# A change to a kernel

A Trainium2 kernel in raw Bass. Each change is traced through the code before it is run; then its result is given, and at the end why.

## The inputs

The reference program's inputs, by name, type and shape:

~~~text
x: float32 [4096, 256]
adj: float32 [4096, 4096]
L0_gnn_W: float32 [256, 256]
L0_gnn_b: float32 [256]
L1_gnn_W: float32 [256, 256]
~~~

## The kernel

This version passes the check below. Parts that the changes do not touch are left out, as marked.

~~~python
from contextlib import ExitStack
import concourse.bass as bass
from concourse import mybir
P = 128
N = 4096
F = 256
T = N // P
C = 4
Q = T // C
W = C * P
CHUNKS = Q * Q
RAW = 3
BYTES = 9
RING = 3
HIDS = 8
BANKS = 8
KT = F // P
G = F + 4
FW = 2 * F + 4
F32 = mybir.dt.float32
F32R = mybir.dt.float32r
U8 = mybir.dt.uint8
U32 = mybir.dt.uint32
ALU = mybir.AluOpType
ACT = mybir.ActivationFunctionType
AXIS = mybir.AxisListType
LN_EPS = 1e-5
EPS = 1e-10
ATANH_MAX = 0.99999988079071044921875
ATANH_TOP = 8.317766166719343
SERIES_BELOW = 0.25
SERIES = [2.0 / (2 * n + 1) for n in range(6)]
FIRST = [(0, 8), (8, 16), (16, 24), (24, 28), (28, 32)]
SECOND = [(0, 8), (8, 16), (16, 24), (24, 28), (28, 32)]
def adj_resnorm(nc, x, x_cols, adj_cols, w0, bias, w1, out):
    x_rows = x.rearrange("(q p c) f -> p q (c f)", p=P, c=C)
    out_rows = out.rearrange("(q p c) f -> q p (c f)", p=P, c=C)
    with ExitStack() as ctx:
        def sb(name, shape, dt=F32):
            return ctx.enter_context(nc.sbuf_tensor(name, shape, dt))
        def sem(name):
            return ctx.enter_context(nc.semaphore(name))
        feats = sb("feats", [P, T, FW], F32R)
        nodes = sb("nodes", [P, T, F])
        wide = sb("wide", [P, T * G])
        ring = sb("ring", [P, RING, C, W], F32R)
        raw = sb("raw", [P, RAW, C, W])
        marks = sb("marks", [P, BYTES, C, W], U8)
        w0_sb = sb("w0_sb", [P, KT, F])
        w1_sb = sb("w1_sb", [P, KT, F])
        bias_sb = sb("bias_sb", [P, F])
        ident = sb("ident", [P, P])
        x1T = sb("x1T", [P, 2, F])
        junk = sb("junk", [P, F])
        deg_parts = sb("deg_parts", [P, T, Q])
        stats = sb("stats", [P, T, 6])
        moments = sb("moments", [P, T, 2])
        spread = sb("spread", [P, 2, T])
        roots = sb("roots", [P, 2, T])
        exponents = sb("exponents", [P, 2, T])
        halves = sb("halves", [P, 2, T])
        pair = sb("pair", [P, 2, T])
        pair_roots = sb("pair_roots", [P, 2, T])
        below = sb("below", [P, T], U32)
        one = {n: sb(n, [P, T]) for n in (
            "deg", "inv_deg", "ratio", "mx_ss", "nom_ss", "u_ss", "x_norm", "v1", "v2", "v3", "arg", "fun",
            "mx_square", "mx_norm", "scale", "gamma1", "coef", "inv_den", "alpha", "den", "u_square", "u_norm",
            "variance", "rstd", "warm")}
        xT = wide[:, 0:T * F].rearrange("p (q k i) -> p q k i", q=Q, k=KT)
        x_again = wide[:, 0:T * F].rearrange("p (t f) -> p t f", t=T)
        mx = x_again
        sums = wide[:, :].rearrange("p (t g) -> p t g", t=T)
        hid = nodes[:, T - HIDS:T, :]
        banks = ctx.enter_context(nc.psum_tensor("banks", [P, BANKS, 512], F32))
        acc = banks[:, 0:C, :]
        p_rows = banks[:, C:C + 2, :]
        p_dense = banks[:, C + 2:C + 4, :]
        w0_landed = sem("w0_landed")
        bias_landed = sem("bias_landed")
        w1_landed = sem("w1_landed")
        xT_landed = [sem(f"xT_landed{q}") for q in range(Q)]
        x_landed = [sem(f"x_landed{g}") for g in range(4)]
        raw_landed = [sem(f"raw_landed{i}") for i in range(RAW)]
        const_ready = sem("const_ready")
        dense_done = sem("dense_done")
        hid_ready = sem("hid_ready")
        hi_done = sem("hi_done")
# ... lines 88 to 90 left out
        chunk_done = sem("chunk_done")
        tile_done = sem("tile_done")
        hi_stored = sem("hi_stored")
        sum_ready = sem("sum_ready")
        x1_ready = sem("x1_ready")
        x1_transposed = sem("x1_transposed")
        x1T_stored = sem("x1T_stored")
        mx_done = sem("mx_done")
        mx_stored = sem("mx_stored")
        scale_ready = sem("scale_ready")
# ... lines 101 to 116 left out
        def _(sp):
            def load_xT(q):
                sp.dma_start(xT[:, q, :, :], x_cols[q]).then_inc(xT_landed[q], 16)
            def load_chunk(n):
                if RAW <= n < CHUNKS + RAW:
                    sp.wait_ge(marked, n - RAW + 1)
                if n >= CHUNKS + RAW:
                    sp.wait_ge(ring_ready, n - RAW + 1)
                sp.dma_start(raw[:, n % RAW, :, :], adj_cols[(n % CHUNKS) // Q, n % Q])\
                    .then_inc(raw_landed[n % RAW], 16)
            sp.dma_start(w0_sb[:, :, :], w0.rearrange("(k p) n -> p k n", p=P)).then_inc(w0_landed, 16)
            load_xT(0)
            sp.dma_start(bias_sb[:, :], bias.rearrange("(a n) -> a n", a=1).broadcast_to((P, F)))\
                .then_inc(bias_landed, 16)
            load_xT(1)
            load_chunk(0)
            load_xT(2)
            load_chunk(1)
            load_xT(3)
            load_chunk(2)
            for q in range(4, Q):
                load_xT(q)
            for n in range(RAW, CHUNKS):
                load_chunk(n)
                if n == 12:
                    sp.wait_ge(dense_done, T)
                    for g in range(4):
                        sp.dma_start(x_again[:, 8 * g:8 * (g + 1), :].rearrange("p (q c) f -> p q (c f)", c=C),
                                     x_rows[:, 2 * g:2 * (g + 1), :]).then_inc(x_landed[g], 16)
                if n == 20:
                    sp.dma_start(w1_sb[:, :, :], w1.rearrange("(k p) n -> p k n", p=P)).then_inc(w1_landed, 16)
            for n in range(CHUNKS, 2 * CHUNKS):
                load_chunk(n)
            for q in range(Q):
                sp.wait_ge(rows_out, C * (q + 1))
                sp.dma_start(out_rows[q], nodes[:, C * q:C * (q + 1), :].rearrange("p c f -> p (c f)"))\
                    .then_inc(out_stored, 16)
            sp.wait_ge(out_stored, 16 * Q)
        @block.gpsimd
        def _(pool):
            pool.memset(ident[:, :], 0.0).then_inc(const_ready, 1)
            pool.wait_ge(const_ready, 1)
            pool.affine_select(out=ident[:, :], in_=ident[:, :], compare_op=ALU.not_equal, fill=1.0, base=0,
                               pattern=[[-1, P]], channel_multiplier=1).then_inc(const_ready, 1)
            pool.memset(exponents[:, 0, :], -0.5)
            pool.memset(exponents[:, 1, :], 0.5)
            pool.memset(halves[:, :, :], 0.5)
            pool.memset(one["warm"][:, :], 0.5)
            pool.memset(feats[:, :, 2 * F + 1:2 * F + 2].bitcast(F32), 1.0)
            pool.memset(feats[:, :, 2 * F + 3:FW].bitcast(F32), 0.0).then_inc(const_ready, 1)
            for t in range(T):
                pool.wait_ge(hi_done, t + 1)
                pool.tensor_tensor(feats[:, t, F:2 * F], hid[:, t % HIDS, :], feats[:, t, 0:F].bitcast(F32),
                                   ALU.subtract).then_inc(split_done, 1)
            class Asked:
                made = 0
            def power(dst, src, exponent):
                Asked.made += 1
                pool.wait_ge(pow_arg, Asked.made)
                pool.tensor_tensor(dst, src, exponent, ALU.pow).then_inc(pow_done, 1)
            def spread_roots(g):
                at = slice(*FIRST[g])
                power(roots[:, :, at], spread[:, :, at], exponents[:, :, at])
            def length(g):
                at = slice(*FIRST[g])
                power(one["mx_norm"][:, at], one["mx_square"][:, at], halves[:, 0, at])
            pool.wait_ge(const_ready, 3)
            spread_roots(0)
            spread_roots(1)
            length(0)
            spread_roots(2)
            length(1)
            spread_roots(3)
            length(2)
            spread_roots(4)
            length(3)
            length(4)
            for g in range(len(SECOND)):
                at = slice(*SECOND[g])
                power(pair_roots[:, :, at], pair[:, :, at], halves[:, :, at])
                power(one["u_norm"][:, at], one["u_square"][:, at], halves[:, 0, at])
                power(one["rstd"][:, at], one["variance"][:, at], exponents[:, 0, at])
        @block.scalar
        def _(act):
            class Asked:
                made, warmed = 0, 0
            def warm(which):
                act.wait_ge(warmed, Asked.warmed) if Asked.warmed else None
                Asked.warmed += 1
                act.activation(one["warm"][:, 1:2], one["warm"][:, 0:1], which).then_inc(warmed, 1)
            def function(at, which, following):
                Asked.made += 1
                act.wait_ge(act_arg, Asked.made)
                act.activation(one["fun"][:, at], one["arg"][:, at], which).then_inc(act_done, 1)
                if following is not None:
                    warm(following)
            def high_part(t):
                act.wait_ge(hid_ready, t + 1)
                act.activation(feats[:, t, 0:F], hid[:, t % HIDS, :], ACT.Copy).then_inc(hi_done, 1)
            def convert(n):
                if n < CHUNKS:
                    act.wait_ge(marked, n + 1)
                    src = marks[:, n % BYTES, :, :]
                else:
                    act.wait_ge(raw_landed[n % RAW], 16 * (n // RAW + 1))
                    src = raw[:, n % RAW, :, :]
                if n >= RING:
                    act.wait_ge(chunk_done, n - RING + 1)
                act.activation(ring[:, n % RING, :, :], src, ACT.Copy).then_inc(ring_ready, 1)
            def wait_tile(b, c):
                if c < C - 1:
                    act.wait_ge(tile_done, (C - 1) * b + c + 1)
                else:
                    act.wait_ge(chunk_done, Q * (b + 1))
            def store_high(b):
                for c in range(C):
                    t = C * b + c
                    wait_tile(b, c)
                    act.activation(nodes[:, t, :], acc[:, c, 0:F], ACT.Copy).then_inc(hi_stored, 1)
            def store_x1T(t):
                act.wait_ge(x1_transposed, t + 1)
                act.wait_ge(mx_done, t - 1) if t > 1 else None
                act.activation(x1T[:, t % 2, :], p_rows[:, t % 2, 0:F], ACT.Copy).then_inc(x1T_stored, 1)
            def store_mx(t):
                act.wait_ge(mx_done, t + 1)
                act.activation(mx[:, t, :], p_dense[:, t % 2, 0:F], ACT.Copy).then_inc(mx_stored, 1)
                act.wait_ge(mx_stored, 2 * t + 1)
                act.activation(junk[:, :], p_dense[:, t % 2, 0:F], ACT.Square,
                               accum_out=one["mx_ss"][:, t:t + 1]).then_inc(mx_stored, 1)
            def middle(first, end):
                for t in range(first, end):
                    store_x1T(t)
                    if t > 0:
                        store_mx(t - 1)
            def high_features(q):
                act.wait_ge(chunk_done, CHUNKS - Q + q + 1)
                for t in range(C * q, C * (q + 1)):
                    act.activation(feats[:, t, 0:F], mx[:, t, :], ACT.Identity, scale=one["scale"][:, t:t + 1])\
                        .then_inc(hi1_done, 1)
            def store_sums(b):
                for c in range(C):
                    t = C * b + c
                    wait_tile(Q + b, c)
                    act.activation(sums[:, t, :], acc[:, c, 0:G], ACT.Copy).then_inc(sums_stored, 1)
                    act.wait_ge(squares_stored, t)
                    act.activation(junk[:, :], acc[:, c, 0:F], ACT.Square,
                                   accum_out=one["nom_ss"][:, t:t + 1]).then_inc(squares_stored, 1)
            def squares(first, end):
                for t in range(first, end):
                    act.wait_ge(square_arg, t + 1)
                    act.wait_ge(u_ss_done, t)
                    act.activation(junk[:, :], sums[:, t, 0:F], ACT.Square,
                                   accum_out=one["u_ss"][:, t:t + 1]).then_inc(u_ss_done, 1)
            act.wait_ge(const_ready, 3)
            for q in range(Q):
                for t in range(C * q, C * (q + 1)):
                    high_part(t)
                if q < RING:
                    convert(q)
            for n in range(RING, CHUNKS - 6):
                convert(n)
                if n % Q == 1 and n > Q:
                    store_high(n // Q - 1)
            convert(CHUNKS - 6)
            warm(ACT.Ln)
            middle(0, 4)
            convert(CHUNKS - 5)
            middle(4, 8)
            store_mx(7)
            convert(CHUNKS - 4)
            function(slice(0, 8), ACT.Ln, ACT.Tanh)
            store_x1T(8)
            middle(9, 12)
            convert(CHUNKS - 3)
            function(slice(0, 8), ACT.Tanh, ACT.Ln)
            middle(12, 16)
            store_mx(15)
            convert(CHUNKS - 2)
            for q in range(2):
                act.wait_ge(scale_ready, 1)
                high_features(q)
            function(slice(8, 16), ACT.Ln, ACT.Tanh)
            store_x1T(16)
            middle(17, 20)
            convert(CHUNKS - 1)
            function(slice(8, 16), ACT.Tanh, ACT.Ln)
            middle(20, 24)
            store_mx(23)
            convert(CHUNKS)
            act.wait_ge(scale_ready, 2)
            high_features(2)
            high_features(3)
            convert(CHUNKS + 1)
            store_high(Q - 1)
            function(slice(16, 24), ACT.Ln, ACT.Tanh)
            store_x1T(24)
            middle(25, 28)
            store_mx(27)
            function(slice(16, 24), ACT.Tanh, ACT.Ln)
            convert(CHUNKS + 2)
            act.wait_ge(scale_ready, 3)
            high_features(4)
            high_features(5)
            convert(CHUNKS + 3)
            function(slice(24, 28), ACT.Ln, ACT.Tanh)
            function(slice(24, 28), ACT.Tanh, ACT.Ln)
            act.wait_ge(scale_ready, 4)
            high_features(6)
            convert(CHUNKS + 4)
            store_x1T(28)
            middle(29, 32)
            store_mx(31)
            convert(CHUNKS + 5)
            function(slice(28, 32), ACT.Ln, ACT.Tanh)
            function(slice(28, 32), ACT.Tanh, ACT.Ln)
            act.wait_ge(scale_ready, 5)
            high_features(7)
            convert(CHUNKS + 6)
            convert(CHUNKS + 7)
            ends = {end // C - 1: g for g, (_, end) in enumerate(SECOND)}
            for b in range(Q):
# ... lines 338 to 357 left out
        def _(pe):
            def hidden(t):
                q, c = divmod(t, C)
                if c == 0:
                    pe.wait_ge(xT_landed[q], 16)
                if t >= BANKS:
                    pe.wait_ge(hid_ready, t - BANKS + 1)
                for k in range(KT):
                    last = pe.matmul(banks[:, t % BANKS, 0:F], xT[:, q, k, c * P:(c + 1) * P], w0_sb[:, k, :],
                                     start=(k == 0), stop=(k == KT - 1))
                last.then_inc(dense_done, 1)
            def chunk0(n):
                b, q = divmod(n, Q)
                pe.wait_ge(ring_ready, n + 1)
                if b == 0:
                    pe.wait_ge(split_done, C * (q + 1))
                for i in range(C):
                    if q == 0:
                        if b == 0:
                            pe.wait_ge(hid_ready, T - BANKS + i + 1)
                        else:
                            pe.wait_ge(sum_ready, C * (b - 1) + i + 1)
                    for c in range(C):
                        last = pe.matmul(acc[:, i, :], ring[:, n % RING, c, i * P:(i + 1) * P],
                                         feats[:, C * q + c, 0:2 * F],
                                         start=(q == 0 and c == 0), stop=(q == Q - 1 and c == C - 1))
                    if q == Q - 1 and i < C - 1:
                        last.then_inc(tile_done, 1)
                return last
            def chunk1(m):
                b, q = divmod(m, Q)
                n = CHUNKS + m
                pe.wait_ge(ring_ready, n + 1)
                if b == 0:
                    pe.wait_ge(feats_ready, q + 1)
                for i in range(C):
                    if q == 0:
                        if b == 0:
                            pe.wait_ge(sum_ready, C * (Q - 1) + i + 1)
                        else:
                            pe.wait_ge(squares_stored, C * (b - 1) + i + 1)
                    for c in range(C):
                        t = C * q + c
                        columns = ring[:, n % RING, c, i * P:(i + 1) * P]
                        pe.matmul(acc[:, i, 0:G], columns, feats[:, t, F:FW],
                                  start=(t == 0), stop=False)
                        last = pe.matmul(acc[:, i, 0:F], columns, feats[:, t, 0:F],
                                         start=False, stop=(t == T - 1))
                    if q == Q - 1 and i < C - 1:
                        last.then_inc(tile_done, 1)
                return last
            def transpose_x1(t):
                pe.wait_ge(x1_ready, t + 1)
                if t > 1:
                    pe.wait_ge(x1T_stored, t - 1)
                for k in range(KT):
                    last = pe.transpose(p_rows[:, t % 2, k * P:(k + 1) * P], nodes[:, t, k * P:(k + 1) * P], ident[:, :])
                last.then_inc(x1_transposed, 1)
            def dense1(t):
                pe.wait_ge(x1T_stored, t + 1)
                if t > 1:
                    pe.wait_ge(mx_stored, 2 * (t - 1))
                for k in range(KT):
                    last = pe.matmul(p_dense[:, t % 2, 0:F], x1T[:, t % 2, k * P:(k + 1) * P], w1_sb[:, k, :],
                                     start=(k == 0), stop=(k == KT - 1))
                last.then_inc(mx_done, 1)
            def middle(first, end):
                for t in range(first, end):
                    transpose_x1(t)
                    if t > first:
                        dense1(t - 1)
                dense1(end - 1)
            pe.wait_ge(w0_landed, 16)
            for t in range(T):
                hidden(t)
            pe.wait_ge(const_ready, 3)
            for n in range(CHUNKS):
                chunk0(n).then_inc(chunk_done, 1)
                if n == CHUNKS - 1 - 6:
                    pe.wait_ge(w1_landed, 16)
                if CHUNKS - 7 <= n < CHUNKS - 1:
                    i = n - (CHUNKS - 7)
                    middle(4 * i, 4 * (i + 1))
            for m in range(CHUNKS):
                chunk1(m).then_inc(chunk_done, 1)
                if m == 0:
                    middle(24, 28)
                if m == 3:
                    middle(28, 32)
        @block.vector
        def _(dve):
            class Steps:
                made = 0
            def link(ins):
                Steps.made += 1
                ins.then_inc(step, 1)
                dve.wait_ge(step, Steps.made)
            class Asked:
                pow, act = 0, 0
            def ask_power():
                Asked.pow += 1
                dve.sem_inc(pow_arg, 1)
                return Asked.pow
            def ask_function():
                Asked.act += 1
                dve.sem_inc(act_arg, 1)
                return Asked.act
            def hidden(t):
                dve.wait_ge(dense_done, t + 1)
                if t >= HIDS:
                    dve.wait_ge(split_done, t - HIDS + 1)
                dve.tensor_tensor(hid[:, t % HIDS, :], banks[:, t % BANKS, 0:F], bias_sb[:, :], ALU.add)\
                    .then_inc(hid_ready, 1)
            def mark(n):
                b, q = divmod(n, Q)
                dve.wait_ge(raw_landed[n % RAW], 16 * (n // RAW + 1))
                if n >= BYTES:
                    dve.wait_ge(ring_ready, n - BYTES + 1)
                for c in range(C):
                    last = dve.tensor_scalar(marks[:, n % BYTES, c, :], raw[:, n % RAW, c, :], 0.0, None,
                                             ALU.not_equal, ALU.add,
                                             accum_out=deg_parts[:, C * q + c, b:b + 1])
                last.then_inc(marked, 1)
            def add_low(b):
                for c in range(C):
                    t = C * b + c
                    dve.wait_ge(hi_stored, t + 1)
                    dve.tensor_tensor(nodes[:, t, :], acc[:, c, F:2 * F], nodes[:, t, :], ALU.add)\
                        .then_inc(sum_ready, 1)
            def degrees():
                dve.wait_ge(marked, CHUNKS)
                link(dve.tensor_reduce(one["deg"][:, :], deg_parts[:, :, :], axis=AXIS.X, op=ALU.add))
                link(dve.reciprocal(one["inv_deg"][:, :], one["deg"][:, :]))
            def statistics(tiles, residual):
                for t in tiles:
                    last = residual(t)
                link(last)
                for t in tiles:
                    last = dve.bn_stats(stats[:, t, :], nodes[:, t, :])
                link(last)
                for t in tiles:
                    last = dve.bn_aggr(moments[:, t, :], stats[:, t, :])
                link(last)
            def residual0(t):
                return dve.scalar_tensor_tensor(out=nodes[:, t, :], in0=nodes[:, t, :],
                                                scalar=one["inv_deg"][:, t:t + 1], in1=x_again[:, t, :],
                                                op0=ALU.mult, op1=ALU.add)
            def spreads(g):
                first, end = FIRST[g]
                at = slice(first, end)
                dve.wait_ge(x_landed[first // 8], 16)
                dve.wait_ge(sum_ready, end)
                statistics(range(first, end), residual0)
                dve.tensor_scalar(spread[:, 1, at], moments[:, at, 1], float(F), 1e-38, ALU.mult, ALU.max)
                link(dve.tensor_scalar(spread[:, 0, at], moments[:, at, 1], LN_EPS, None, ALU.add))
                return ask_power()
            def normalised(g, asked):
                dve.wait_ge(pow_done, asked)
                for t in range(*FIRST[g]):
                    dve.tensor_scalar(nodes[:, t, :], nodes[:, t, :], moments[:, t, 0:1], roots[:, 0, t:t + 1],
                                      ALU.subtract, ALU.mult).then_inc(x1_ready, 1)
            def ask_artanh(at, a):
                def c(n):
                    return one[n][:, at]
                link(dve.tensor_scalar(c("v1"), a, ATANH_MAX, None, ALU.min))
                dve.tensor_scalar(c("v2"), c("v1"), -1.0, 1.0, ALU.mult, ALU.add)
                link(dve.tensor_scalar(c("v3"), c("v1"), 1.0, None, ALU.add))
                link(dve.reciprocal(c("v2"), c("v2")))
                link(dve.tensor_tensor(c("arg"), c("v3"), c("v2"), ALU.mult))
                asked = ask_function()
                dve.tensor_scalar(below[:, at], c("v1"), SERIES_BELOW, None, ALU.is_lt)
                link(dve.tensor_tensor(c("v2"), c("v1"), c("v1"), ALU.mult))
                link(dve.tensor_scalar(c("v3"), c("v2"), SERIES[-1], None, ALU.mult))
                for s in SERIES[-2:0:-1]:
                    link(dve.scalar_tensor_tensor(out=c("v3"), in0=c("v3"), scalar=s, in1=c("v2"),
                                                  op0=ALU.add, op1=ALU.mult))
                link(dve.scalar_tensor_tensor(out=c("v3"), in0=c("v3"), scalar=SERIES[0], in1=c("v1"),
                                              op0=ALU.add, op1=ALU.mult))
                return asked
            def artanh2(at, asked):
                dve.wait_ge(act_done, asked)
                link(dve.copy_predicated(one["fun"][:, at], below[:, at], one["v3"][:, at]))
            def x1_lengths(g):
                at = slice(*FIRST[g])
                xn = one["x_norm"][:, at]
                link(dve.tensor_tensor(xn, roots[:, 1, at], roots[:, 0, at], ALU.mult))
                link(dve.tensor_scalar(xn, xn, EPS, None, ALU.max))
                return ask_artanh(at, xn)
            def x1_ratio(g, asked):
                at = slice(*FIRST[g])
                artanh2(at, asked)
                link(dve.reciprocal(one["v1"][:, at], one["x_norm"][:, at]))
                link(dve.scalar_tensor_tensor(out=one["ratio"][:, at], in0=one["fun"][:, at], scalar=0.5,
                                              in1=one["v1"][:, at], op0=ALU.mult, op1=ALU.mult))
            def mx_lengths(g):
                first, end = FIRST[g]
                at = slice(first, end)
                dve.wait_ge(mx_stored, 2 * end)
                link(dve.tensor_scalar(one["mx_square"][:, at], one["mx_ss"][:, at], EPS * EPS, None, ALU.max))
                return ask_power()
            def weigh(g, asked):
                at = slice(*FIRST[g])
                def c(n):
                    return one[n][:, at]
                dve.wait_ge(pow_done, asked)
                link(dve.tensor_tensor(c("arg"), c("mx_norm"), c("ratio"), ALU.mult))
                tanh = ask_function()
                dve.tensor_scalar(c("v2"), c("mx_norm"), EPS, None, ALU.is_gt)
                link(dve.reciprocal(c("v1"), c("mx_norm")))
                link(dve.tensor_tensor(c("v2"), c("v1"), c("v2"), ALU.mult))
                dve.wait_ge(act_done, tanh)
                link(dve.tensor_tensor(c("v1"), c("fun"), c("v2"), ALU.mult))
                link(dve.tensor_tensor(c("v2"), c("v1"), c("v1"), ALU.mult))
                link(dve.tensor_tensor(c("v2"), c("v2"), c("mx_ss"), ALU.mult))
                link(dve.tensor_scalar(c("v2"), c("v2"), -1.0, 1.0, ALU.mult, ALU.add))
                link(dve.reciprocal(c("v2"), c("v2")))
                link(dve.tensor_scalar(c("v2"), c("v2"), 2.0, 1e-15, ALU.mult, ALU.max))
                dve.tensor_scalar(c("gamma1"), c("v2"), 1.0, None, ALU.subtract).then_inc(step, 1)
                Steps.made += 1
                link(dve.tensor_tensor(c("scale"), c("v1"), c("v2"), ALU.mult))
                dve.sem_inc(scale_ready, 1)
            def low_features(q):
                at = slice(C * q, C * (q + 1))
                dve.wait_ge(chunk_done, CHUNKS - Q + q + 1)
                link(dve.tensor_copy(feats[:, at, 2 * F], one["gamma1"][:, at]))
                dve.tensor_tensor(feats[:, at, 2 * F + 2], one["gamma1"][:, at], feats[:, at, 2 * F].bitcast(F32),
                                  ALU.subtract)
                for t in range(C * q, C * (q + 1)):
                    dve.wait_ge(hi1_done, t + 1)
                    last = dve.scalar_tensor_tensor(out=feats[:, t, F:2 * F], in0=mx[:, t, :],
                                                    scalar=one["scale"][:, t:t + 1],
                                                    in1=feats[:, t, 0:F].bitcast(F32),
                                                    op0=ALU.mult, op1=ALU.subtract)
                last.then_inc(feats_ready, 1)
            dve.wait_ge(bias_landed, 16)
            for q in range(Q):
# ... lines 594 to 596 left out
                    mark(q)
            for n in range(6, CHUNKS):
                mark(n)
                if n % Q == 0 and n >= 2 * Q:
                    add_low(n // Q - 2)
            degrees()
            s0 = spreads(0)
            add_low(Q - 2)
            s1 = spreads(1)
            normalised(0, s0)
            l0 = x1_lengths(0)
            normalised(1, s1)
            x1_ratio(0, l0)
            m0 = mx_lengths(0)
            s2 = spreads(2)
            weigh(0, m0)
            l1 = x1_lengths(1)
            normalised(2, s2)
            x1_ratio(1, l1)
            m1 = mx_lengths(1)
            low_features(0)
            low_features(1)
            s3 = spreads(3)
            weigh(1, m1)
            l2 = x1_lengths(2)
            normalised(3, s3)
            x1_ratio(2, l2)
            m2 = mx_lengths(2)
            low_features(2)
            low_features(3)
            add_low(Q - 1)
            s4 = spreads(4)
            weigh(2, m2)
            l3 = x1_lengths(3)
            normalised(4, s4)
            x1_ratio(3, l3)
            m3 = mx_lengths(3)
            low_features(4)
            low_features(5)
            weigh(3, m3)
            low_features(6)
            l4 = x1_lengths(4)
            x1_ratio(4, l4)
            m4 = mx_lengths(4)
            weigh(4, m4)
            low_features(7)
            def midpoint(g):
                first, end = SECOND[g]
                at = slice(first, end)
                def c(n):
                    return one[n][:, at]
                dve.wait_ge(sums_stored, end)
                dve.wait_ge(squares_stored, end)
# ... lines 650 to 682 left out
            def residual1(t):
                return dve.scalar_tensor_tensor(out=nodes[:, t, :], in0=sums[:, t, 0:F],
                                                scalar=one["coef"][:, t:t + 1], in1=nodes[:, t, :],
                                                op0=ALU.mult, op1=ALU.add)
            def mapped(g):
                first, end = SECOND[g]
                at = slice(first, end)
                def c(n):
                    return one[n][:, at]
# ... lines 692 to 701 left out
                return ask_power()
            def last_norm(g, asked):
                dve.wait_ge(pow_done, asked)
                for t in range(*SECOND[g]):
                    dve.tensor_scalar(nodes[:, t, :], nodes[:, t, :], moments[:, t, 0:1], one["rstd"][:, t:t + 1],
                                      ALU.subtract, ALU.mult).then_inc(rows_out, 1)
# ... lines 708 to 710 left out
_INS = ["x", "adj", "L0_gnn_W", "L0_gnn_b", "L1_gnn_W"]
def kernel(**inputs):
# ... lines 713 to 727 left out
    for name, a in laid.items():
        a = _np.ascontiguousarray(a)
        arrays[f"in_{name}_dram"] = a
        args.append(nc.dram_tensor(f"in_{name}_dram", a.shape, _mybir.dt.from_np(a.dtype), kind="ExternalInput").ap())
    args.append(nc.dram_tensor("out_0_dram", (N, F), F32, kind="ExternalOutput").ap())
# ... lines 733 to 736 left out
~~~

## The check

Each version is built for the chip and then run in the instruction-level simulator with its race detector on. The run must end, and the outputs must be finite and agree with the reference within bounds. A version can fail by a data race, a semaphore race, a deadlock, NaN or inf, wrong values, a read of memory that it has not written, or a refusal by the build. The simulator fills memory that was never written with NaN and refuses most reads of bytes that still belong to an earlier tile.

## Change 1, to the kernel above

~~~diff
--- before.py
+++ after.py
@@ -30,7 +30,8 @@
 ATANH_TOP = 8.317766166719343
 SERIES_BELOW = 0.25
 SERIES = [2.0 / (2 * n + 1) for n in range(6)]
-FIRST = [(0, 8), (8, 16), (16, 24), (24, 28), (28, 32)]
+LENGTHS = [(0, 28), (28, 32)]
+WEIGHTS = [(0, 8), (8, 16), (16, 24), (24, 28), (28, 32)]
 SECOND = [(0, 8), (8, 16), (16, 24), (24, 28), (28, 32)]
 def adj_resnorm(nc, x, x_cols, adj_cols, w0, bias, w1, out):
     x_rows = x.rearrange("(q p c) f -> p q (c f)", p=P, c=C)
@@ -50,7 +51,7 @@
         w1_sb = sb("w1_sb", [P, KT, F])
         bias_sb = sb("bias_sb", [P, F])
         ident = sb("ident", [P, P])
-        x1T = sb("x1T", [P, 2, F])
+        x1T_sb = sb("x1T_sb", [P, 2 * F])
         junk = sb("junk", [P, F])
         deg_parts = sb("deg_parts", [P, T, Q])
         stats = sb("stats", [P, T, 6])
@@ -75,6 +76,7 @@
         acc = banks[:, 0:C, :]
         p_rows = banks[:, C:C + 2, :]
         p_dense = banks[:, C + 2:C + 4, :]
+        x1T = [x1T_sb[:, :], w0_sb[:, :, :].rearrange("p k n -> p (k n)")]
         w0_landed = sem("w0_landed")
         bias_landed = sem("bias_landed")
         w1_landed = sem("w1_landed")
@@ -138,12 +140,13 @@
                 load_xT(q)
             for n in range(RAW, CHUNKS):
                 load_chunk(n)
-                if n == 12:
-                    sp.wait_ge(dense_done, T)
-                    for g in range(4):
-                        sp.dma_start(x_again[:, 8 * g:8 * (g + 1), :].rearrange("p (q c) f -> p q (c f)", c=C),
-                                     x_rows[:, 2 * g:2 * (g + 1), :]).then_inc(x_landed[g], 16)
-                if n == 20:
+                if n >= 24 and n % 6 == 0 and n < 48:
+                    g = (n - 24) // 6
+                    if g == 0:
+                        sp.wait_ge(dense_done, T)
+                    sp.dma_start(x_again[:, 8 * g:8 * (g + 1), :].rearrange("p (q c) f -> p q (c f)", c=C),
+                                 x_rows[:, 2 * g:2 * (g + 1), :]).then_inc(x_landed[g], 16)
+                if n == 50:
                     sp.dma_start(w1_sb[:, :, :], w1.rearrange("(k p) n -> p k n", p=P)).then_inc(w1_landed, 16)
             for n in range(CHUNKS, 2 * CHUNKS):
                 load_chunk(n)
@@ -174,21 +177,19 @@
                 Asked.made += 1
                 pool.wait_ge(pow_arg, Asked.made)
                 pool.tensor_tensor(dst, src, exponent, ALU.pow).then_inc(pow_done, 1)
-            def spread_roots(g):
-                at = slice(*FIRST[g])
+            def spread_roots(q):
+                at = slice(C * q, C * (q + 1))
                 power(roots[:, :, at], spread[:, :, at], exponents[:, :, at])
             def length(g):
-                at = slice(*FIRST[g])
+                at = slice(*WEIGHTS[g])
                 power(one["mx_norm"][:, at], one["mx_square"][:, at], halves[:, 0, at])
             pool.wait_ge(const_ready, 3)
-            spread_roots(0)
-            spread_roots(1)
+            for q in range(Q - 1):
+                spread_roots(q)
             length(0)
-            spread_roots(2)
             length(1)
-            spread_roots(3)
             length(2)
-            spread_roots(4)
+            spread_roots(Q - 1)
             length(3)
             length(4)
             for g in range(len(SECOND)):
@@ -233,21 +234,26 @@
                     t = C * b + c
                     wait_tile(b, c)
                     act.activation(nodes[:, t, :], acc[:, c, 0:F], ACT.Copy).then_inc(hi_stored, 1)
-            def store_x1T(t):
-                act.wait_ge(x1_transposed, t + 1)
-                act.wait_ge(mx_done, t - 1) if t > 1 else None
-                act.activation(x1T[:, t % 2, :], p_rows[:, t % 2, 0:F], ACT.Copy).then_inc(x1T_stored, 1)
-            def store_mx(t):
-                act.wait_ge(mx_done, t + 1)
-                act.activation(mx[:, t, :], p_dense[:, t % 2, 0:F], ACT.Copy).then_inc(mx_stored, 1)
-                act.wait_ge(mx_stored, 2 * t + 1)
-                act.activation(junk[:, :], p_dense[:, t % 2, 0:F], ACT.Square,
-                               accum_out=one["mx_ss"][:, t:t + 1]).then_inc(mx_stored, 1)
-            def middle(first, end):
-                for t in range(first, end):
-                    store_x1T(t)
-                    if t > 0:
-                        store_mx(t - 1)
+            def store_x1T(u):
+                act.wait_ge(x1_transposed, u + 1)
+                if u > 1:
+                    act.wait_ge(mx_done, u - 1)
+                act.activation(x1T[u % 2], p_rows[:, u % 2, :], ACT.Copy).then_inc(x1T_stored, 1)
+            def store_mx(u):
+                act.wait_ge(mx_done, u + 1)
+                act.activation(mx[:, 2 * u:2 * u + 2, :], p_dense[:, u % 2, :].rearrange("p (a f) -> p a f", a=2),
+                               ACT.Copy).then_inc(mx_stored, 1)
+                for h in range(2):
+                    act.wait_ge(mx_stored, 3 * u + h + 1)
+                    act.activation(junk[:, :], p_dense[:, u % 2, h * F:(h + 1) * F], ACT.Square,
+                                   accum_out=one["mx_ss"][:, 2 * u + h:2 * u + h + 1]).then_inc(mx_stored, 1)
+            def middle(q, between):
+                if q > 0:
+                    store_mx(2 * q - 1)
+                store_x1T(2 * q)
+                convert(between)
+                store_x1T(2 * q + 1)
+                store_mx(2 * q)
             def high_features(q):
                 act.wait_ge(chunk_done, CHUNKS - Q + q + 1)
                 for t in range(C * q, C * (q + 1)):
@@ -277,58 +283,42 @@
                 convert(n)
                 if n % Q == 1 and n > Q:
                     store_high(n // Q - 1)
-            convert(CHUNKS - 6)
+            store_high(Q - 2)
             warm(ACT.Ln)
-            middle(0, 4)
-            convert(CHUNKS - 5)
-            middle(4, 8)
-            store_mx(7)
-            convert(CHUNKS - 4)
-            function(slice(0, 8), ACT.Ln, ACT.Tanh)
-            store_x1T(8)
-            middle(9, 12)
-            convert(CHUNKS - 3)
-            function(slice(0, 8), ACT.Tanh, ACT.Ln)
-            middle(12, 16)
-            store_mx(15)
-            convert(CHUNKS - 2)
-            for q in range(2):
-                act.wait_ge(scale_ready, 1)
-                high_features(q)
-            function(slice(8, 16), ACT.Ln, ACT.Tanh)
-            store_x1T(16)
-            middle(17, 20)
-            convert(CHUNKS - 1)
-            function(slice(8, 16), ACT.Tanh, ACT.Ln)
-            middle(20, 24)
-            store_mx(23)
-            convert(CHUNKS)
+            for q in range(4):
+                middle(q, CHUNKS - 6 + q)
+            function(slice(*LENGTHS[0]), ACT.Ln, ACT.Tanh)
+            middle(4, CHUNKS - 2)
+            function(slice(*WEIGHTS[0]), ACT.Tanh, None)
+            function(slice(*WEIGHTS[1]), ACT.Tanh, None)
+            act.wait_ge(scale_ready, 1)
+            high_features(0)
+            middle(5, CHUNKS - 1)
             act.wait_ge(scale_ready, 2)
+            high_features(1)
             high_features(2)
+            middle(6, CHUNKS)
+            function(slice(*WEIGHTS[2]), ACT.Tanh, None)
             high_features(3)
+            store_mx(2 * 7 - 1)
             convert(CHUNKS + 1)
             store_high(Q - 1)
-            function(slice(16, 24), ACT.Ln, ACT.Tanh)
-            store_x1T(24)
-            middle(25, 28)
-            store_mx(27)
-            function(slice(16, 24), ACT.Tanh, ACT.Ln)
-            convert(CHUNKS + 2)
             act.wait_ge(scale_ready, 3)
             high_features(4)
+            convert(CHUNKS + 2)
             high_features(5)
+            function(slice(*WEIGHTS[3]), ACT.Tanh, ACT.Ln)
             convert(CHUNKS + 3)
-            function(slice(24, 28), ACT.Ln, ACT.Tanh)
-            function(slice(24, 28), ACT.Tanh, ACT.Ln)
             act.wait_ge(scale_ready, 4)
             high_features(6)
+            function(slice(*LENGTHS[1]), ACT.Ln, ACT.Tanh)
             convert(CHUNKS + 4)
-            store_x1T(28)
-            middle(29, 32)
-            store_mx(31)
+            store_x1T(14)
+            store_x1T(15)
+            store_mx(14)
             convert(CHUNKS + 5)
-            function(slice(28, 32), ACT.Ln, ACT.Tanh)
-            function(slice(28, 32), ACT.Tanh, ACT.Ln)
+            store_mx(15)
+            function(slice(*WEIGHTS[4]), ACT.Tanh, ACT.Ln)
             act.wait_ge(scale_ready, 5)
             high_features(7)
             convert(CHUNKS + 6)
@@ -366,7 +356,7 @@
                     last = pe.matmul(banks[:, t % BANKS, 0:F], xT[:, q, k, c * P:(c + 1) * P], w0_sb[:, k, :],
                                      start=(k == 0), stop=(k == KT - 1))
                 last.then_inc(dense_done, 1)
-            def chunk0(n):
+            def chunk0(n, between):
                 b, q = divmod(n, Q)
                 pe.wait_ge(ring_ready, n + 1)
                 if b == 0:
@@ -381,10 +371,12 @@
                         last = pe.matmul(acc[:, i, :], ring[:, n % RING, c, i * P:(i + 1) * P],
                                          feats[:, C * q + c, 0:2 * F],
                                          start=(q == 0 and c == 0), stop=(q == Q - 1 and c == C - 1))
-                    if q == Q - 1 and i < C - 1:
+                    if i == C - 1:
+                        last.then_inc(chunk_done, 1)
+                    elif q == Q - 1:
                         last.then_inc(tile_done, 1)
-                return last
-            def chunk1(m):
+                    between(i)
+            def chunk1(m, between):
                 b, q = divmod(m, Q)
                 n = CHUNKS + m
                 pe.wait_ge(ring_ready, n + 1)
@@ -403,47 +395,51 @@
                                   start=(t == 0), stop=False)
                         last = pe.matmul(acc[:, i, 0:F], columns, feats[:, t, 0:F],
                                          start=False, stop=(t == T - 1))
-                    if q == Q - 1 and i < C - 1:
+                    if i == C - 1:
+                        last.then_inc(chunk_done, 1)
+                    elif q == Q - 1:
                         last.then_inc(tile_done, 1)
-                return last
-            def transpose_x1(t):
-                pe.wait_ge(x1_ready, t + 1)
-                if t > 1:
-                    pe.wait_ge(x1T_stored, t - 1)
-                for k in range(KT):
-                    last = pe.transpose(p_rows[:, t % 2, k * P:(k + 1) * P], nodes[:, t, k * P:(k + 1) * P], ident[:, :])
+                    between(i)
+            def transpose_x1(u):
+                pe.wait_ge(x1_ready, 2 * u + 2)
+                if u > 1:
+                    pe.wait_ge(x1T_stored, u - 1)
+                for h in range(2):
+                    for k in range(KT):
+                        last = pe.transpose(p_rows[:, u % 2, h * F + k * P:h * F + (k + 1) * P],
+                                            nodes[:, 2 * u + h, k * P:(k + 1) * P], ident[:, :])
                 last.then_inc(x1_transposed, 1)
-            def dense1(t):
-                pe.wait_ge(x1T_stored, t + 1)
-                if t > 1:
-                    pe.wait_ge(mx_stored, 2 * (t - 1))
-                for k in range(KT):
-                    last = pe.matmul(p_dense[:, t % 2, 0:F], x1T[:, t % 2, k * P:(k + 1) * P], w1_sb[:, k, :],
-                                     start=(k == 0), stop=(k == KT - 1))
+            def dense1(u):
+                pe.wait_ge(x1T_stored, u + 1)
+                if u > 1:
+                    pe.wait_ge(mx_stored, 3 * (u - 1))
+                for h in range(2):
+                    for k in range(KT):
+                        last = pe.matmul(p_dense[:, u % 2, h * F:(h + 1) * F],
+                                         x1T[u % 2][:, h * F + k * P:h * F + (k + 1) * P], w1_sb[:, k, :],
+                                         start=(k == 0), stop=(k == KT - 1))
                 last.then_inc(mx_done, 1)
-            def middle(first, end):
-                for t in range(first, end):
-                    transpose_x1(t)
-                    if t > first:
-                        dense1(t - 1)
-                dense1(end - 1)
+            def nothing(i):
+                pass
+            def middle(q):
+                def between(i):
+                    if i < 2:
+                        transpose_x1(2 * q + i)
+                    else:
+                        dense1(2 * q + i - 2)
+                return between
             pe.wait_ge(w0_landed, 16)
             for t in range(T):
                 hidden(t)
             pe.wait_ge(const_ready, 3)
-            for n in range(CHUNKS):
-                chunk0(n).then_inc(chunk_done, 1)
-                if n == CHUNKS - 1 - 6:
-                    pe.wait_ge(w1_landed, 16)
-                if CHUNKS - 7 <= n < CHUNKS - 1:
-                    i = n - (CHUNKS - 7)
-                    middle(4 * i, 4 * (i + 1))
+            for n in range(CHUNKS - Q):
+                chunk0(n, nothing)
+            pe.wait_ge(w1_landed, 16)
+            for q in range(Q - 1):
+                chunk0(CHUNKS - Q + q, middle(q))
+            chunk0(CHUNKS - 1, nothing)
             for m in range(CHUNKS):
-                chunk1(m).then_inc(chunk_done, 1)
-                if m == 0:
-                    middle(24, 28)
-                if m == 3:
-                    middle(28, 32)
+                chunk1(m, middle(Q - 1) if m == 3 else nothing)
         @block.vector
         def _(dve):
             class Steps:
@@ -502,18 +498,17 @@
                 return dve.scalar_tensor_tensor(out=nodes[:, t, :], in0=nodes[:, t, :],
                                                 scalar=one["inv_deg"][:, t:t + 1], in1=x_again[:, t, :],
                                                 op0=ALU.mult, op1=ALU.add)
-            def spreads(g):
-                first, end = FIRST[g]
-                at = slice(first, end)
-                dve.wait_ge(x_landed[first // 8], 16)
-                dve.wait_ge(sum_ready, end)
-                statistics(range(first, end), residual0)
+            def spreads(q):
+                at = slice(C * q, C * (q + 1))
+                dve.wait_ge(x_landed[q // 2], 16)
+                dve.wait_ge(sum_ready, C * (q + 1))
+                statistics(range(C * q, C * (q + 1)), residual0)
                 dve.tensor_scalar(spread[:, 1, at], moments[:, at, 1], float(F), 1e-38, ALU.mult, ALU.max)
                 link(dve.tensor_scalar(spread[:, 0, at], moments[:, at, 1], LN_EPS, None, ALU.add))
                 return ask_power()
-            def normalised(g, asked):
+            def normalised(q, asked):
                 dve.wait_ge(pow_done, asked)
-                for t in range(*FIRST[g]):
+                for t in range(C * q, C * (q + 1)):
                     dve.tensor_scalar(nodes[:, t, :], nodes[:, t, :], moments[:, t, 0:1], roots[:, 0, t:t + 1],
                                       ALU.subtract, ALU.mult).then_inc(x1_ready, 1)
             def ask_artanh(at, a):
@@ -538,25 +533,25 @@
                 dve.wait_ge(act_done, asked)
                 link(dve.copy_predicated(one["fun"][:, at], below[:, at], one["v3"][:, at]))
             def x1_lengths(g):
-                at = slice(*FIRST[g])
+                at = slice(*LENGTHS[g])
                 xn = one["x_norm"][:, at]
                 link(dve.tensor_tensor(xn, roots[:, 1, at], roots[:, 0, at], ALU.mult))
                 link(dve.tensor_scalar(xn, xn, EPS, None, ALU.max))
                 return ask_artanh(at, xn)
             def x1_ratio(g, asked):
-                at = slice(*FIRST[g])
+                at = slice(*LENGTHS[g])
                 artanh2(at, asked)
                 link(dve.reciprocal(one["v1"][:, at], one["x_norm"][:, at]))
                 link(dve.scalar_tensor_tensor(out=one["ratio"][:, at], in0=one["fun"][:, at], scalar=0.5,
                                               in1=one["v1"][:, at], op0=ALU.mult, op1=ALU.mult))
             def mx_lengths(g):
-                first, end = FIRST[g]
+                first, end = WEIGHTS[g]
                 at = slice(first, end)
-                dve.wait_ge(mx_stored, 2 * end)
+                dve.wait_ge(mx_stored, 3 * end // 2)
                 link(dve.tensor_scalar(one["mx_square"][:, at], one["mx_ss"][:, at], EPS * EPS, None, ALU.max))
                 return ask_power()
             def weigh(g, asked):
-                at = slice(*FIRST[g])
+                at = slice(*WEIGHTS[g])
                 def c(n):
                     return one[n][:, at]
                 dve.wait_ge(pow_done, asked)
@@ -597,46 +592,38 @@
                     mark(q)
             for n in range(6, CHUNKS):
                 mark(n)
-                if n % Q == 0 and n >= 2 * Q:
-                    add_low(n // Q - 2)
+                if n % Q == Q - 1 and n >= 2 * Q - 1 and n < CHUNKS - 1:
+                    add_low(n // Q - 1)
             degrees()
-            s0 = spreads(0)
+            asked = spreads(0)
             add_low(Q - 2)
-            s1 = spreads(1)
-            normalised(0, s0)
-            l0 = x1_lengths(0)
-            normalised(1, s1)
-            x1_ratio(0, l0)
+            for q in range(1, Q - 1):
+                following = spreads(q)
+                normalised(q - 1, asked)
+                asked = following
+            normalised(Q - 2, asked)
+            logarithm = x1_lengths(0)
+            x1_ratio(0, logarithm)
             m0 = mx_lengths(0)
-            s2 = spreads(2)
+            m1 = mx_lengths(1)
             weigh(0, m0)
-            l1 = x1_lengths(1)
-            normalised(2, s2)
-            x1_ratio(1, l1)
-            m1 = mx_lengths(1)
+            weigh(1, m1)
             low_features(0)
             low_features(1)
-            s3 = spreads(3)
-            weigh(1, m1)
-            l2 = x1_lengths(2)
-            normalised(3, s3)
-            x1_ratio(2, l2)
             m2 = mx_lengths(2)
             low_features(2)
+            weigh(2, m2)
             low_features(3)
             add_low(Q - 1)
-            s4 = spreads(4)
-            weigh(2, m2)
-            l3 = x1_lengths(3)
-            normalised(4, s4)
-            x1_ratio(3, l3)
+            asked = spreads(Q - 1)
             m3 = mx_lengths(3)
             low_features(4)
+            normalised(Q - 1, asked)
             low_features(5)
             weigh(3, m3)
+            logarithm = x1_lengths(1)
             low_features(6)
-            l4 = x1_lengths(4)
-            x1_ratio(4, l4)
+            x1_ratio(1, logarithm)
             m4 = mx_lengths(4)
             weigh(4, m4)
             low_features(7)
~~~

### Trace

1. The hunks, in order.
 - Constants: `FIRST` is replaced by `LENGTHS` (two groups) and `WEIGHTS` (five).
 - `x1T` becomes a list of two 512-wide buffers: `x1T_sb`, and a flat view of `w0_sb`.
 - sp: the x loads move to n = 24, 30, 36, 42, and the w1 load to n = 50.
 - pool: `spread_roots` now works per q of 4 tiles. The order is q 0..6, lengths 0, 1, 2, then q 7, lengths 3, 4.
 - act helpers: `store_x1T`, `store_mx` and `middle` handle tile pairs u. `mx_stored` counts 3 per pair, and a `convert` sits inside `middle`.
 - act main: `store_high(Q - 2)` is added after the convert loop, and the order of converts, functions and high features changes.
 - pe: `chunk_done` moves inside the chunks. `between(i)` interleaves `transpose_x1(u)` and `dense1(u)`.
 - dve: `spreads` and `normalised` work per q. `add_low` moves to n % 8 == 7. The tail is reordered.

2. Buffers. `x1T_sb[:, :]` is [P, 512], the same bytes as the old [P, 2, 256], so space does not grow. `w0_sb` is read by the hidden matmuls of the 32 tiles. `store_x1T(1)` writes it only after `x1_transposed` reaches 2, and the PE increments that after its hidden loop and chunk work. TensorE matmuls complete in program order (the Trainium skill, TensorE page), so those reads are finished. This closes.

3. Loads. At n = 24, `sp.wait_ge(dense_done, T)` protects the xT bytes that x_again overlays. Group g lands at n = 24 + 6g, so g = 3 at 42. `spreads(q)` waits `x_landed[q // 2]`, and q = 7 gives 3. w1 at n = 50 is waited on before chunk 56, and loading chunk 50 needs only `marked` 48. No cycle arises.

4. Power order. DVE asks s0..s6, then m0, m1, m2, s7, m3, m4. Pool serves q 0..6, lengths 0, 1, 2, q 7, lengths 3, 4. The two lists are the same.

5. Pair counts. `store_mx(u)` makes one copy and two squares, so 3 increments. The waits are 3u + 1 and 3u + 2 before the squares. `dense1(u)` waits 3(u - 1), which covers pair u - 2 in the same bank. `mx_lengths` waits 3·end/2: 12, 24, 36, 42, 48, for pairs 4, 8, 12, 14, 16. The copy moves 512 fp32, one full bank. In `dense1` the second half's `start` clears bits over the bank (PSUM page), but the first half's group is already complete and its data stays. Correct.

6. Does moving `add_low` starve the PE? `add_low(b)` follows `mark(8b+15)`, which waits `ring_ready` 8b+7. The PE stalls at chunk 8b+8 for `sum_ready`, and by then ring_ready 8b+8 has been met. For b = 0, mark(15) waits ring_ready 7. For b = 5, mark(55) waits 47. Both are reachable. `store_high(b)` is reached after convert(8b+9), which needs `marked` 8b+10 and `chunk_done` 8b+7. No cycle.

7. How often is block 6 stored by `store_high`? The loop header is unchanged: `for n in range(RING, CHUNKS - 6):`, so n = 3..57. Its body stores when `n % Q == 1 and n > Q`. n = 9 gives block 0, n = 17 gives 1, and so on to n = 49 for block 5. n = 57 gives 57 // 8 - 1 = 6. Since 57 < 58, block 6 is stored inside the loop. The added line after the loop, `store_high(Q - 2)`, is `store_high(6)` once more. The old text had `convert(CHUNKS - 6)` there, with no second store.

8. What does the second call do? For c = 0 it waits `tile_done` 19, already reached, and for c = 3 `chunk_done` 56, already reached. So nothing new is waited for. It reads `acc[:, c, 0:F]`, writes `nodes[:, 24..27, :]` again and raises `hi_stored` from 28 to 32.

9. What does DVE do with those tiles? `add_low(6)` runs after `spreads(0)`. It waits `hi_stored` 25, 26, 27, 28, all met by the first call. It then reads `acc[:, c, F:2F]`, and reads and writes `nodes[:, 24 + c, :]`. Is it ordered after the second ACT copy? Its wait values are those of the first call, and DVE waits on no later ACT increment before it. Is the second copy ordered after DVE? ACT waits nothing from DVE between the two calls. The ACT write and the DVE read and write of nodes tile 24 are therefore unordered, on every schedule. The two engines may also touch the same bank and quadrants together, which the PSUM page calls a collision.

10. The PE as well: chunk 56, i = 0, waits `sum_ready` 25, which the first store and `add_low(6)` can supply. It then starts block 7 in `acc[:, 0, :]` while the second copy may still read that bank. Nothing makes the PE wait for the second copy before chunk 56, i = 0. If that copy runs late, nodes loses the added low part, or takes partial sums of block 7.

11. Later, `add_low(7)` waits `hi_stored` 29..32, values the duplicate call has already supplied. The real `store_high(7)` comes after `convert(CHUNKS + 1)` and raises the count to 36. DVE may thus read and write nodes 28..31 and acc before block 7 is finished or stored: a second unordered pair, on nodes and on PSUM. All increments of `hi_stored` come from one engine, in order, so the damage appears at the data.

12. Deadlock in the middle part. PE chunk 56+q interleaves pairs 2q and 2q+1. ACT's `middle(q, 58 + q)` stores the first, converts, then stores the second. `convert(58)` needs chunk_done 56, and chunk 58 needs it only after chunk 57's work. `function(slice(0, 28), Ln)` needs normalised tiles 0..27, which depend on sums and powers only. Tanh 0 and 1 need mx_stored 12 and 24, and `middle(4)` brings pair 7. Tanh 2 needs 36, and `middle(6)` brings pair 11. `high_features(3)` uses scales of tiles 12..15, already in the second weight group. Pairs 14 and 15 run in chunk1(3), whose ring slot `convert(CHUNKS + 3)` fills earlier. No cycle is found, so the run reaches the race.

13. Ranking. The duplicate store of block 6 is certain, with no semaphore edge against DVE's `add_low(6)` or the PE's chunk 56, i = 0. It is met around chunks 55 to 57, before the early pass of `add_low(7)` and before any wrong output could be compared. The left-out parts of the kernel and of `midpoint` and `mapped` come later or elsewhere and add no order to it. The forecast is a report from the race detector on nodes 24..27 or on the acc banks.

Verdict before the run: it fails with a data race (chance of passing: 3 in 100).

### Result

The version failed with a data race.

~~~text
PsumBankConflict: PSUM bank conflict (core 0): Activation READ(banks) and the earlier DVE READ(banks) both use PSUM bank 0, partitions 0-31, and nothing orders them: the earlier instruction is DVE instruction #329 and engine Activation is only synchronized with DVE instructions through #288.
Prior Instruction I-5574 : DVE TensorTensor wait:S[hi_stored]>=25 out=[dt.float32@nodes_set+6144:[[8192, 128], [1, 256]]] in=[dt.float32@banks_set+256:[[4096, 128], [1, 256]], dt.float32@nodes_set+6144:[[8192, 128], [1, 256]]] op=AluOpType.add  update:S[sum_ready]++1
Current Instruction I-767 : ACT Activation wait:S[tile_done]>=19 out=[dt.float32@nodes_set+6144:[[8192, 128], [1, 256]]] in=[dt.float32@banks_set:[[4096, 128], [1, 256]], 0, 1, 0] func=ActivationFunctionType.Copy  update:S[hi_stored]++1
~~~

## Trying a fix

Steps 7 to 9 found this fault. The Activation instruction waiting `tile_done` >= 19 is the second copy of tile 24 (offset 6144 = 24 · 256); DVE #329, waiting `hi_stored` >= 25, is `add_low(6)`, released by the first copy. Only the added `store_high(Q - 2)` must go.

~~~diff
--- before.py
+++ after.py
@@ -284,5 +284,4 @@
                 if n % Q == 1 and n > Q:
                     store_high(n // Q - 1)
-            store_high(Q - 2)
             warm(ACT.Ln)
             for q in range(4):
~~~

Block 6 is now stored once, at n = 57, so `hi_stored` stands at 28 until the store of block 7 raises it to 32, and `add_low(7)` again waits for real copies. No space or other count moves. What remains is a fault hidden behind this one in the pair handling, the `w0_sb` reuse or the reordered tail; the power order, the function order and the chunk waits recount without a cycle, so a pass is likely. Chance of passing: 88 in 100.

The patched version passed the check.

The pass confirms that the kernel, with one store of block 6, runs without a conflict and within the bounds; the patched version was not run on a chip. The patch cures the fault and adds no order. It gives up nothing of the change except a repeated copy. The pair handling, the reuse of `w0_sb` and the new tail passed together, and no run tested one of them alone.

## Why change 1 failed

The deciding rule is in the message and on the PSUM page: two engines on one bank and quadrant need an order, reads included. Before the change each block had one store, and `add_low` waited on `hi_stored` for it, which put ACT before DVE. A chip is exposed too: that page gives an error and wrong data for overlapping reads, and by the code a late copy overwrites the sum in `nodes` (not run).

The trace in hindsight. Steps 7 to 9 decided it and hold. Step 12 is false in "depend on sums and powers only": `spreads` also waits on `x_landed[q // 2]`, and `degrees` before it on `marked` 64. Its conclusion of no cycle is supported by the pass of the patched version. The early pass of `add_low(7)` in step 11 follows from the code, but the failing run does not show it; in the patched version `hi_stored` stands at 28 before block 7 is stored, so it cannot arise. The PE overlap of step 10 was likewise not shown, and it goes with the second copy. The left-out lines decided nothing here.

To carry over. When a store call is added beside a loop that issues the same store under a modulus, evaluate the modulus over the loop's whole range, its last trip included, to see whether that block is already stored. If it is, look for an order between the second copy and the consumer: a count that the first copy already meets gives none.
